# A change to a kernel

A Trainium2 kernel in Tile for eight cores. Each change is traced through the code before it is run; then its result is given, and at the end why.

## The kernel

This version passes the check below. Parts that the changes do not touch are left out, as marked.

~~~python
import math
import numpy as np
import concourse.bass as bass
from concourse import mybir
from concourse.libnrt import ArmIdentity, logical_to_physical_core_id
from concourse.replica_groups import get_dma_mask_from_physical
F16 = mybir.dt.float16
F32 = mybir.dt.float32
BF16 = mybir.dt.bfloat16
I32 = mybir.dt.int32
ACT = mybir.ActivationFunctionType
ALU = mybir.AluOpType
GROUPS = [list(range(8))]
NB = 16
NT = 16
C = 128
H2 = 64
KW = 8
SLOTS = 17
LAND = 3
def input_shard_spec():
    return {}
class Buf:
    def __init__(self, tag, dt=None):
        self.tag, self.dt, self.left, self.t = tag, dt, 0, None
        self.free = 0.0
class Op:
    def __init__(self, eng, cost, fn, unit):
        self.eng, self.cost, self.fn, self.unit = eng, cost, fn, unit
        self.deps, self.bufs, self.end, self.lag = set(), [], None, None
class Sched:
    LAT = 0.25
    SAME = 0.12
    WIDE = {"x": BF16, "x2": BF16, "xT": BF16, "sq": BF16, "f": F16, "ig": F16, "sp": F16, "xh": F16, "t": F16, "rb": F16}
    def __init__(self, tc, pool):
        self.tc, self.pool, self.ops, self.unit, self.tags, self.hist = tc, pool, [], 0, {}, {}
    def tag(self, name, bufs, shape, dt, pool=None):
        self.tags[name] = [[0.0, (pool or self.pool).tile(shape, dt, name=f"{name}_{i}", tag=f"{name}_{i}", bufs=1)] for i in range(bufs)]
    def buf(self, tag):
        return Buf("F", self.WIDE[tag]) if tag in self.WIDE else Buf(tag)
    def key(self):
        return Buf(None)
    def rec(self, eng, cost, fn, reads, writes, hold=()):
        o = Op(eng, cost, fn, self.unit)
        norm = lambda z: z if isinstance(z, tuple) else (z, None)
        for kind, zs in ((0, reads), (1, writes)):
            for z in zs:
                b, part = norm(z)
                for q, k, p in self.hist.setdefault(id(b), []):
                    if (k or kind) and (p is None or part is None or p == part):
                        o.deps.add(q)
        for kind, zs in ((0, reads), (1, writes)):
            for z in zs:
                b, part = norm(z)
                self.hist[id(b)].append((o, kind, part))
                if b not in o.bufs:
                    o.bufs.append(b)
        for b in hold:
            if b not in o.bufs:
                o.bufs.append(b)
        for b in o.bufs:
            b.left += 1
        o.deps.discard(o)
        self.ops.append(o)
        return o
    def lat(self, d, o):
        return self.SAME if d.eng == o.eng else self.LAT
    def modulo(self, ops, period):
        inside = set(ops)
        tail, lead = {}, {}
# ... lines 71 to 86 left out
        busy, start, done = {}, {}, set()
        def clear(eng, t, c):
            a = t % period
            for x, y in busy.get(eng, ()):
                if a < y and x < a + c or a < y + period and x + period < a + c or a + period < y and x < a + period + c:
                    return False
            return True
# ... lines 94 to 116 left out
        todo = set(range(len(clusters)))
# ... lines 118 to 148 left out
    def order(self):
        groups = {}
        for o in self.ops:
            groups.setdefault(o.unit, []).append(o)
        full = [u for u in sorted(groups) if 0 <= u < NB]
        ref = groups[full[0]]
        load = {}
        for o in ref:
            load[o.eng] = load.get(o.eng, 0.0) + o.cost
        load.pop("D")
        period = max(load.values())
        start = None
        while start is None:
            period += 0.5
            start = self.modulo(ref, period)
        self.period = period
        when = {}
        for u in full:
            for o, m in zip(groups[u], ref):
                when[o] = start[m] + period * u
        for o in self.ops:
            if o not in when:
                base = 0.0 if o.unit < 0 else period * NB
                when[o] = max([base] + [when[d] + d.cost + 2 * self.lat(d, o) for d in o.deps])
        pos = {o: i for i, o in enumerate(self.ops)}
        return sorted(self.ops, key=lambda o: (when[o], pos[o]))
    def run(self):
        queue, order, free = self.order(), [], {}
        while queue:
            for i, o in enumerate(queue[:600]):
                want = [b for b in o.bufs if b.tag and b.t is None]
                if all(d.end is not None for d in o.deps) and all(
                    sum(z[0] is not None for z in self.tags[b.tag]) >= sum(c.tag == b.tag for c in want) for b in want
                ):
                    break
            else:
                raise RuntimeError("no step can run")
            del queue[i]
            order.append(o)
            s = free.get(o.eng, 0.0)
            for d in o.deps:
                s = max(s, d.end + self.lat(d, o))
            for b in want:
                slot = min((z for z in self.tags[b.tag] if z[0] is not None), key=lambda z: z[0])
                s = max(s, slot[0] + self.LAT)
                slot[0], b.slot = None, slot
                b.t = slot[1][:] if b.dt in (None, F16) else slot[1][:].bitcast(b.dt)
            free[o.eng] = s + (0.05 if o.eng == "D" else o.cost)
            o.end = s + o.cost
            for b in o.bufs:
                b.left -= 1
                b.free = max(b.free, o.end)
                if b.left == 0 and b.tag:
                    b.slot[0] = b.free
        self.total = max(o.end for o in order)
        for o in order:
            o.fn()
# ... lines 206 to 219 left out
def kernel(tc, ins, outs):
    nc = tc.nc
    V, S, G, T = nc.vector, nc.scalar, nc.gpsimd, nc.tensor
    out = outs[0]
    def tt(o, a, b, op=ALU.mult, eng=None):
        (eng or V).tensor_tensor(o, a, b, op)
    def ts(o, a, m, c, eng=None):
        (eng or V).tensor_scalar(o, a, m, c, ALU.mult, ALU.add)
    eye = np.eye(128)
# ... lines 229 to 232 left out
    phase_d = nc.inline_tensor(_phase_table(), "phase_tab")
    const_d = nc.inline_tensor(consts.astype(np.float16), "const_tab")
    mask_d = nc.inline_tensor(maskv, "mask_tab")
    rows_d = nc.dram_tensor("ln_rows", [NB + 2, 2 * NT, 128], F16)
    pid = nc.partition_id()
    xtok = ins["x"].rearrange("b h w c -> (b h w) c")
    xrows = ins["x"].rearrange("b h w c -> b (h w c)").rearrange("b (n f) -> b n f", f=2048)
    xhalo = ins["x"].rearrange("b h w c -> b (h w c)").rearrange("b (n t c) -> b n t c", t=8, c=128)
    hoff = nc.sync.snap((pid * 256 + 2047) % 2048)
    with tc.sbuf_pool(name="keep", bufs=1) as keep:
        tln = keep.tile([128, NB * NT, 128], F16, name="tln")
        tlh = keep.tile([128, 128], F16, name="tlh")
        stdv = keep.tile([128, NB, NT + 1], F32, name="stdv")
        cst = keep.tile([128, 512], F16, name="cst")
        eyeb = keep.tile([128, 128], BF16, name="eyeb")
        oneb = keep.tile([128, 1], BF16, name="oneb")
        mask = keep.tile([128, 1], F32, name="mask")
        wcn = keep.tile([128, 128], F32, name="wcn")
        vt = keep.tile([128, 128], F16, name="vt")
        bnv = keep.tile([128, 16], F32, name="bnv")
        gam = keep.tile([128, 2], BF16, name="gam")
        mine = keep.tile([128, 2], F32, name="mine")
        every = keep.tile([128, 8, 2], F32, name="every")
        eye16, neye, cen16, one16 = (cst[:, 128 * i : 128 * i + 128] for i in range(4))
        nc.sync.dma_start(out=cst[:], in_=const_d[:, :])
        nc.sync.dma_start(out=mask[:], in_=mask_d[bass.ds(pid, 1)].rearrange("o p f -> (o p) f"))
        nc.sync.dma_start(out=gam[:, 0:1], in_=ins["L0_ffn_gamma"].rearrange("(p o) -> p o", o=1))
        nc.sync.dma_start(out=gam[:, 1:2], in_=ins["L0_ffn_beta"].rearrange("(p o) -> p o", o=1))
        halfc = keep.tile([128, 1], F32, name="halfc")
        V.memset(halfc[:], 0.5)
        V.tensor_copy(eyeb[:], eye16)
        V.memset(oneb[:], 1.0 / 128)
        E_ = mybir.EngineType
        with (
            tc.sbuf_pool(name="par", bufs=1) as par,
            tc.psum_pool(name="psa", bufs=1) as psa,
            tc.psum_pool(name="psg", bufs=1) as psg,
            tc.sbuf_pool(name="wk", bufs=1) as wk,
            tc.psum_pool(name="psk", bufs=1) as psk,
            tc.manual_schedule(engines={E_.PE, E_.DVE, E_.Activation, E_.Pool, E_.SP}),
        ):
            if True:
                gr = psk.tile([128, 512], F32, name="gr")
                gs = psk.tile([128, 512], F32, name="gs")
                sc = Sched(tc, wk)
                sc.unit = -1
                rec = sc.rec
                sc.tag("pg", 2, [128, 8, 128], F32, psg)
                gk, parK = sc.key(), sc.key()
                ar = par.tile([128, SLOTS, H2], F16, name="ar")
                a2 = par.tile([128, SLOTS, H2], F16, name="a2")
                acr = par.tile([128, SLOTS, C], F16, name="acr")
                br = par.tile([128, SLOTS, H2], F16, name="br")
                bcr = par.tile([128, SLOTS, C], F16, name="bcr")
                wg = par.tile([128, 3, 128], F16, name="wg")
                brow = par.tile([1, 3, 128], F16, name="brow")
                wraw = par.tile([128, 5, 128], BF16, name="wraw")
                cenb = par.tile([128, 128], BF16, name="cenb")
                wtr = par.tile([128, 128], BF16, name="wtr")
                braw = par.tile([1, 3, 128], BF16, name="braw")
                eps8 = par.tile([128, 1], F32, name="eps8")
                flat = tln[:].rearrange("p a b -> p (a b)")
                pos = [flat.shape[1]]
                def scratch(parts, n, dt):
                    w_ = n * (2 if dt == F32 else 1)
                    pos[0] -= w_
                    v = flat[0:parts, pos[0] : pos[0] + w_]
                    return v.bitcast(dt) if dt != F16 else v
                s3 = lambda v: v.rearrange("p (a b) -> p a b", a=SLOTS)
                ph = scratch(113, SLOTS * 128, F16)
                cf = scratch(113, 256, BF16)
                cf16 = scratch(113, 256, F16)
                ap_ = s3(scratch(128, SLOTS * 256, F32))
                w1, w2, w3, w4 = (s3(scratch(128, SLOTS * H2, F32)) for _ in range(4))
                for i, n in enumerate(["L0_conv_Wf", "L0_conv_Wi", "L0_conv_Wd", "L0_ffn_W", "L0_ffn_V"]):
                    nc.scalar.dma_start(out=wraw[:, i], in_=ins[n][:, :])
                for i, n in enumerate(["L0_conv_bf", "L0_conv_bi", "L0_conv_bd"]):
                    nc.scalar.dma_start(out=braw[:, i], in_=ins[n].rearrange("(o f) -> o f", o=1))
                G.memset(cf, 0.0)
                V.memset(eps8[:], 1e-8)
                nc.scalar.dma_start(out=ph, in_=phase_d[:, bass.ds(nc.scalar.snap(pid * (SLOTS * 128)), SLOTS * 128)])
                for i, n in enumerate(["A", "B"]):
                    re = ins[f"L0_conv_{n}_real"].rearrange("c a b -> (a b) c")
                    im = ins[f"L0_conv_{n}_imag"].rearrange("c a b -> (a b) c")
                    o = 128 * i
                    nc.gpsimd.dma_start(out=cf[0:49, o : o + 64], in_=re)
                    nc.gpsimd.dma_start(out=cf[0:49, o + 64 : o + 128], in_=im)
                    nc.gpsimd.dma_start(out=cf[64:113, o : o + 64], in_=im)
                    nc.gpsimd.dma_start(out=cf[64:113, o + 64 : o + 128], in_=re)
                ld = sc.key()
                rec("D", 4.0, lambda: None, [], [ld])
                wK = sc.key()
                pw = sc.buf("pg")
                pwf = lambda: pw.t[:].rearrange("p a b -> p (a b)")
                def prep():
                    V.tensor_copy(cenb[:], cen16)
                    V.tensor_scalar(brow[:, 0], braw[:, 0], 2.0, None, ALU.add)
                    V.tensor_copy(brow[:, 1:3], braw[:, 1:3])
                ck = sc.key()
                rec("V", 0.3, prep, [ld], [wK, ck])
                def wmm():
                    T.matmul(pwf()[:, 0:384], cenb[:], wraw[:, 0:3].rearrange("p a b -> p (a b)"), start=True, stop=True)
                    T.matmul(pwf()[:, 512:640], wraw[:, 3], eyeb[:], start=True, stop=True)
                    T.matmul(pwf()[:, 640:768], wraw[:, 4], eyeb[:], start=True, stop=True)
                rec("PE", 0.6, wmm, [ck], [pw])
                def wcopy():
                    V.tensor_copy(wg[:].rearrange("p a b -> p (a b)"), pwf()[:, 0:384])
                    V.tensor_copy(wtr[:], pwf()[:, 512:640])
                    V.tensor_copy(vt[:], pwf()[:, 640:768])
                rec("V", 0.9, wcopy, [pw], [wK])
                pw2 = sc.buf("pg")
                pwf2 = lambda: pw2.t[:].rearrange("p a b -> p (a b)")
                rec("PE", 0.3, lambda: T.matmul(pwf2()[:, 0:128], wtr[:], cenb[:], start=True, stop=True), [wK], [pw2])
                rec("V", 0.2, lambda: V.tensor_copy(wcn[:], pwf2()[:, 0:128]), [pw2], [])
                def cfix():
                    V.tensor_copy(cf16, cf)
                    for i in range(2):
                        o = 128 * i
                        ts(cf16[64:113, o + 64 : o + 128], cf[64:113, o + 64 : o + 128], -1.0, 0.0)
                cK, aK = sc.key(), sc.key()
                rec("V", 0.4, cfix, [ld], [cK])
                for s0 in range(0, SLOTS, 4):
                    n = min(4, SLOTS - s0)
                    pa = sc.buf("pg")
                    paf = lambda pa=pa: pa.t[:].rearrange("p a b -> p (a b)")
                    def pmm(s0=s0, n=n, paf=paf):
                        for j in range(n):
                            T.matmul(
                                paf()[:, 256 * j : 256 * j + 256],
                                ph[:, (s0 + j) * 128 : (s0 + j + 1) * 128],
                                cf16,
                                start=True,
                                stop=True,
                            )
# ... lines 367 to 382 left out
                rec("V", 0.7, lambda: V.tensor_scalar(w2, w2, 1e-8, None, ALU.add), [k2, k3], [k2])
                rec("V", 7.0, lambda: V.reciprocal(w2, w2), [k2], [k2])
                rec("V", 1.2, lambda: V.scalar_tensor_tensor(w3, w2, 0.95, w3, ALU.mult, ALU.mult), [k2, k3], [k3])
                rec("S", 1.0, lambda: S.activation(w4, w3, ACT.Square), [k3], [k4])
                rec("V", 1.2, lambda: V.scalar_tensor_tensor(a2[:], w1, 2.0, w4, ALU.mult, ALU.mult), [k1, k4], [(parK, 0)])
# ... lines 388 to 405 left out
                lead = [None]
                def sums(src, xsq, n, ex, s0, tot):
                    pst = sc.buf("pst")
                    def mm():
                        for j in range(n):
                            T.matmul(pst.t[:, j : j + 1], src.t[:, j], oneb[:], start=True, stop=True)
                            T.matmul(pst.t[:, n + j : n + j + 1], xsq.t[:, j], oneb[:], start=True, stop=True)
# ... lines 413 to 423 left out
                def rstd(n, eps, ex, std_out=None):
# ... lines 425 to 467 left out
                    rec("V", 0.13, lambda: V.tensor_copy(rt.t[:], pv()), [prt], [rt])
                    dk = sc.key()
                    rec("D", 1.8, lambda: nc.sync.dma_start(out=rows_d[row], in_=rt.t[:]), [rt], [dk])
                    return row, dk
                def scale(row, dk, s0, n, src, dst, dkey):
                    rb = sc.buf("rb")
                    rd = rec(
# ... lines 475 to 487 left out
                    return rb, rd
                def group(idx, bs):
                    sc.unit = idx
                    n = 1 if bs[0] is None else NT
# ... lines 492 to 504 left out
                def front(b, ex, s, tot):
# ... lines 506 to 521 left out
                    sums(xT, xq, nt, ex, s * nt, tot)
                    return xT
                def loads(b, x, after=()):
                    def loadh():
                        for bb in range(NB):
                            nc.sync.dma_start(
                                out=x.t[8 * bb : 8 * bb + 8, 0],
                                in_=xhalo[bb, bass.ds(hoff, 1)].rearrange("o t c -> (o t) c"),
                            )
                    def loadx():
                        nc.sync.dma_start(
                            out=x.t[:].rearrange("p t c -> p (t c)"),
                            in_=xrows[b, bass.ds(pid * 128, 128), :],
                        )
                    rec("D", 2.8, loadh if b is None else loadx, list(after), [x])
# ... lines 537 to 547 left out
                    def gram():
                        for j in range(NT):
                            fl = dict(start=b == 0 and j == 0, stop=b == NB - 1 and j == NT - 1)
                            T.matmul(gr[:, 0:128], tok.t[:, j], tok.t[:, j], **fl)
                            T.matmul(gs[:, 0:1], tok.t[:, j], one16[:, 0:1], **fl)
                    rec("PE", 1.6, gram, [tok, gk], [gk])
                def mid(b, s, xT, row, dk, ex, tot):
# ... lines 555 to 558 left out
                    R = slice(0, nt)
                    PR = slice(NT, NT + 1) if halo else slice(0, NT)
# ... lines 561 to 569 left out
                    def gate(gi, dst, fn):
                        for k, j0, m in blocks:
                            pg = sc.buf("pg")
                            def mm(j0=j0, m=m, pg=pg):
                                if fn is not None:
                                    for q in range(0, m, 4):
# ... lines 576 to 613 left out
                    def P():
                        return sc.buf("P")
                    def pop(o, a, c, op=ALU.mult, extra=None):
                        pa = a.t[:, R] if False else None
                        ga = (lambda: a.t[:, R]) if isinstance(a, Buf) else a
                        gc = (lambda: c.t[:, R]) if isinstance(c, Buf) else c
                        rd = [z for z in (a, c) if isinstance(z, Buf)] + (extra or [])
                        rec("V", 0.602 * fc, lambda: tt(o.t[:, R], ga(), gc(), op), rd, [o])
                    def pts(o, a, m_, c_):
                        rec("V", 0.335 * fc, lambda: ts(o.t[:, R], a.t[:, R], m_, c_), [a], [o])
                    def sq(src, scale, bias=None):
                        o = P()
                        kw = {"bias": halfc[:]} if bias else {"scale": scale}
                        rec("S", 0.947 * fc, lambda: S.activation(o.t[:, R], src.t[:, R], ACT.Square, **kw), [src], [o])
                        return o
                    def swapmul(o, coef, src, eng, cr, rd):
                        E = V if eng == "V" else G
                        c = (0.602 if eng == "V" else 2.07) * fc
                        rec(eng, c, lambda: E.tensor_tensor(o.t[:, R, lo], coef()[:, cr, lo], src.t[:, R, hi], ALU.mult), rd, [(o, 0)])
                        rec(eng, c, lambda: E.tensor_tensor(o.t[:, R, hi], coef()[:, cr, hi], src.t[:, R, lo], ALU.mult), rd, [(o, 1)])
                    def two(ap):
                        return ap.unsqueeze(2).to_broadcast([128, nt, 2, 64])
                    def v4(t):
                        return t[:, R].rearrange("p t (k c) -> p t k c", k=2)
                    def full(eng, o, fa, fb, rd, op=ALU.mult):
                        E = V if eng == "V" else G
                        c = (1.135 if eng == "V" else 4.0) * fc
                        rec(eng, c, lambda: E.tensor_tensor(v4(o.t), fa(), fb(), op), rd, [o])
                    u = ig
                    p2 = sc.buf("t")
                    swapmul(p2, lambda: bcr, xh, "G", PR, [xh, bK])
                    full("V", xh, lambda: v4(xh.t), lambda: two(br[:, PR]), [xh, bK])
                    full("V", xh, lambda: v4(xh.t), lambda: v4(p2.t), [xh, p2], ALU.add)
                    full("G", u, lambda: v4(sp.t), lambda: v4(ig.t), [sp, ig])
                    h = math.sqrt(0.5)
# ... lines 649 to 664 left out
                    U = c1
# ... lines 666 to 705 left out
                    for k, j0, m in blocks:
                        pg = sc.buf("pg")
                        def mm(j0=j0, m=m, pg=pg):
                            for j in range(m):
                                terms = [(x2, eyeb[:]), (w, eye16), (f, neye), (u, eye16), (g2, eye16)]
                                for i, (tl, idn) in enumerate(terms):
                                    T.matmul(pg.t[:, j], tl.t[:, j0 + j], idn, start=i == 0, stop=i == 4)
# ... lines 713 to 738 left out
                gsb = keep.tile([128, 128], F32, name="gsb")
                sc.unit = NB
                rec("V", 0.3, lambda: (V.tensor_copy(gsb[:], gr[:, 0:128]), V.tensor_copy(mine[:, 0:1], gs[:, 0:1])), [gk], [])
                sc.run()
        with tc.psum_pool(name="psb", bufs=1) as psb:
            wcT32 = keep.tile([128, 128], F32, name="wcT32")
            ey32 = keep.tile([128, 128], F32, name="ey32")
            pm = psb.tile([128, 512], F32, name="pm")
# ... lines 747 to 750 left out
            wgw = keep.tile([128, 128], F32, name="wgw")
            V.tensor_tensor_reduce(wgw[:], wcn[:], pm[:, 384:512], 1.0, 0.0, ALU.mult, ALU.add, mine[:, 1:2])
            V.tensor_copy(every[:, 0], mine[:])
            with tc.collective(replica_groups=GROUPS, shared_outs=[every[:]], sems=1) as cc:
                (recv,) = cc.sems
                cc.remote_dma_broadcast_einops(every[:], mine[:], remote_sem=recv, repeat="R p f -> S p R f")
                cc.wait_inc(recv, 16, acquire=[every[:]])
            tot = bnv[:, 0:2]
            V.tensor_reduce(tot, every[:].rearrange("p r f -> p f r"), mybir.AxisListType.X, ALU.add)
# ... lines 760 to 772 left out
            ws = keep.tile([128, 128], F32, name="ws")
            V.tensor_scalar(ws[:], wcn[:], s_, None, ALU.mult)
            T.transpose(pm[:, 256:384], ws[:], ey32[:])
            wst = keep.tile([128, 128], F16, name="wst")
            V.tensor_copy(wst[:], pm[:, 256:384])
        outv = out.rearrange("b h w c -> b (h w c)").rearrange("b (r p q f) -> r q p b f", r=8, p=128, q=4)
        with (
            tc.sbuf_pool(name="ph2", bufs=1) as ph2,
            tc.psum_pool(name="psr", bufs=1) as psr,
        ):
            land = [ph2.tile([128, 7, 4, 512], BF16, name=f"land{i}") for i in range(LAND)]
            yc = [0]
            def step(g, y, k, warm):
                yc[0] += 1
                pr = psr.tile([128, 4, 128], F32, name=f"pr{yc[0]}", tag=f"pr{g % 2}", bufs=2)
                bs = slice(4 * g, 4 * g + 4)
                view = tln[:].rearrange("p (b t) q -> p b t q", t=NT)
                if warm:
                    hv = tlh[:].rearrange("p (b t) -> p b t", t=8)
                    T.matmul(pr[:, :, 1:128], wst[:], view[:, bs, 8 + k, 0:127], start=True, stop=False)
                    T.matmul(pr[:, :, 1:128], vt[:], y[:, :, 1:128], start=False, stop=True)
                    T.matmul(pr[:, :, 0:1], wst[:], hv[:, bs, k : k + 1], start=True, stop=False)
                    T.matmul(pr[:, :, 0:1], vt[:], y[:, :, 0:1], start=False, stop=True)
                else:
                    T.matmul(pr[:], wst[:], view[:, bs, k, :], start=True, stop=False)
                    T.matmul(pr[:], vt[:], y[:], start=False, stop=True)
                yn = ph2.tile([128, 4, 128], F16, name=f"y{yc[0]}", tag=f"y{g % 2}", bufs=4)
                S.activation(yn[:], pr[:], ACT.Sigmoid, bias=shift)
                return yn
            nchunk = 0
            for pair in range(2):
                ys = {}
                for g in (2 * pair, 2 * pair + 1):
                    y = ph2.tile([128, 4, 128], F16, name=f"yi{g}", tag=f"y{g % 2}", bufs=4)
                    V.memset(y[:], 0.5)
                    ys[g] = y
                for k in range(KW):
                    for g in ys:
                        ys[g] = step(g, ys[g], k, True)
                for g in ys:
                    V.tensor_scalar(ys[g][:, :, 0:1], ys[g][:, :, 0:1], mask[:], None, ALU.mult)
                obs = {}
                for k in range(NT):
                    for g in ys:
                        if k % 4 == 0:
                            obs[g] = ph2.tile([128, 4, 4, 128], BF16, name=f"ob{g}_{k}", tag="ob", bufs=4)
                        y = ys[g] = step(g, ys[g], k, False)
                        yc[0] += 1
                        py = psr.tile([128, 4, 128], F32, name=f"py{yc[0]}", tag="py", bufs=2)
                        pl = psr.tile([128, 4, 128], F32, name=f"pl{yc[0]}", tag="pl", bufs=2)
                        for i in range(4):
                            b = 4 * g + i
                            T.matmul(py[:, i], y[:, i], eye16, start=True, stop=True)
                            T.matmul(pl[:, i], tln[:, b * NT + k], eye16, start=True, stop=True)
                        tmp = ph2.tile([128, 4, 128], F32, name=f"tm{yc[0]}", tag="tm", bufs=2)
                        S.copy(tmp[:], py[:])
                        for i in range(4):
                            b = 4 * g + i
                            V.scalar_tensor_tensor(
                                obs[g][:, i, k % 4], pl[:, i], stdv[:, b, k : k + 1], tmp[:, i], ALU.mult, ALU.add
                            )
                    if k % 4 == 3:
                        for g in ys:
                            q = k // 4
                            ob = obs[g]
                            lt = land[nchunk % LAND]
                            nchunk += 1
                            src = ob[:].rearrange("p b k c -> p b (k c)")
                            with tc.collective(
                                replica_groups=GROUPS, shared_outs=[lt[:]], sems=1, alternate_barrier_sems=True
                            ) as cc:
                                (recv,) = cc.sems
                                for arm in tc.SwitchCoreId([mybir.EngineType.Pool], n=128):
                                    r = arm.logical % 8
                                    base = arm.logical - r
                                    root = logical_to_physical_core_id(base)
                                    if r:
                                        cc.remote_dma(
                                            lt[:, r - 1],
                                            src,
                                            remote_sem=recv,
                                            pid=ArmIdentity(root, n=128).pa.pnc,
                                            routing_id=ArmIdentity(root, n=128).pa.rid,
                                            dma_engine_mask=get_dma_mask_from_physical(arm.pa.phys, root),
                                        )
                                    else:
                                        cc.wait_entry_barrier(synchronizes=[])
                                        inc = sum(
                                            bin(
                                                get_dma_mask_from_physical(
                                                    logical_to_physical_core_id(base + z), arm.pa.phys
                                                )
                                            ).count("1")
                                            for z in range(1, 8)
                                        )
                                        cc.wait_inc(recv, inc, acquire=[lt[:]])
                            with tc.If(pid == 0):
                                bs = slice(4 * g, 4 * g + 4)
                                nc.sync.dma_start(out=outv[0, q, :, bs, :], in_=src)
                                for r in range(1, 8):
                                    nc.sync.dma_start(out=outv[r, q, :, bs, :], in_=lt[:, r - 1])
~~~

## The check

Each version is built for the chip and then run in the instruction-level simulator with its race detector on. The run must end, and the outputs must be finite and agree with the reference within bounds. A version can fail by a data race, a semaphore race, a deadlock, NaN or inf, wrong values, a read of memory that it has not written, or a refusal by the build. The simulator fills memory that was never written with NaN and refuses most reads of bytes that still belong to an earlier tile. Tile gives a tile its slot at its first write; tiles of one tag take their slots in the order in which the code first writes them, while other ready work may be reordered; a deadlock over slots is found when the kernel is built.

## Change 1, to the kernel above

~~~diff
--- before.py
+++ after.py
@@ -18,6 +18,7 @@
 KW = 8
 SLOTS = 17
 LAND = 3
+PARTS = [[2, 2, 4, 4, 4], [4] * 4, [4] * 4, [4] * 4]
 def input_shard_spec():
     return {}
 class Buf:
@@ -31,6 +32,7 @@
 class Sched:
     LAT = 0.25
     SAME = 0.12
+    WINDOW = 50.0
     WIDE = {"x": BF16, "x2": BF16, "xT": BF16, "sq": BF16, "f": F16, "ig": F16, "sp": F16, "xh": F16, "t": F16, "rb": F16}
     def __init__(self, tc, pool):
         self.tc, self.pool, self.ops, self.unit, self.tags, self.hist = tc, pool, [], 0, {}, {}
@@ -168,29 +170,104 @@
                 when[o] = start[m] + period * u
         for o in self.ops:
             if o not in when:
-                base = 0.0 if o.unit < 0 else period * NB
+                base = {-2: 0.0, -1: 30.0}.get(o.unit, period * NB)
                 when[o] = max([base] + [when[d] + d.cost + 2 * self.lat(d, o) for d in o.deps])
+        self.when = when
         pos = {o: i for i, o in enumerate(self.ops)}
         return sorted(self.ops, key=lambda o: (when[o], pos[o]))
-    def run(self):
-        queue, order, free = self.order(), [], {}
+    def feasible(self, queue):
+        have = {k: len(v) for k, v in self.tags.items()}
+        left, done, out, top = {}, set(), [], 0.0
+        queue = list(queue)
         while queue:
-            for i, o in enumerate(queue[:600]):
-                want = [b for b in o.bufs if b.tag and b.t is None]
-                if all(d.end is not None for d in o.deps) and all(
-                    sum(z[0] is not None for z in self.tags[b.tag]) >= sum(c.tag == b.tag for c in want) for b in want
-                ):
+            for i, o in enumerate(queue):
+                want = [b for b in o.bufs if b.tag and id(b) not in left]
+                if o.deps <= done and all(have[b.tag] >= sum(c.tag == b.tag for c in want) for b in want):
                     break
             else:
-                raise RuntimeError("no step can run")
+                raise RuntimeError("no order for the steps")
             del queue[i]
+            for b in o.bufs:
+                if b.tag:
+                    if id(b) not in left:
+                        left[id(b)] = b.left
+                        have[b.tag] -= 1
+                    left[id(b)] -= 1
+                    if left[id(b)] == 0:
+                        have[b.tag] += 1
+            done.add(o)
+            out.append(o)
+            top = self.when[o] = max(top, self.when[o])
+        return out
+    def safe(self, o, want, pending):
+        have = {b.tag: sum(z[0] is not None for z in self.tags[b.tag]) for b in want}
+        for b in want:
+            have[b.tag] -= 1
+        took, left = set(map(id, want)), {}
+        for p in pending:
+            if p is o:
+                return True
+            for b in p.bufs:
+                if b.tag in have:
+                    if b.t is None and id(b) not in took:
+                        took.add(id(b))
+                        have[b.tag] -= 1
+                        if have[b.tag] < 0:
+                            return False
+                    n = left[id(b)] = left.get(id(b), b.left) - 1
+                    if n == 0:
+                        have[b.tag] += 1
+        return True
+    def run(self):
+        queue, order, free = self.feasible(self.order()), [], {}
+        todo = {}
+        for o in queue:
+            todo.setdefault(o.eng, []).append(o)
+        now = 0.0
+        pending = list(queue)
+        while any(todo.values()):
+            best = None
+            edge = min(self.when[l[0]] for l in todo.values() if l) + self.WINDOW + now
+            for e, lst in todo.items():
+                f = free.get(e, 0.0)
+                cand = None
+                for o in lst[:120]:
+                    if self.when[o] > edge:
+                        break
+                    if any(d.end is None for d in o.deps):
+                        continue
+                    want = [b for b in o.bufs if b.tag and b.t is None]
+                    s = f
+                    for d in o.deps:
+                        s = max(s, d.end + self.lat(d, o))
+                    ok = True
+                    for b in want:
+                        av = sorted(z[0] for z in self.tags[b.tag] if z[0] is not None)
+                        k = sum(c.tag == b.tag for c in want)
+                        if len(av) < k:
+                            ok = False
+                            break
+                        s = max(s, av[k - 1] + self.LAT)
+                    if not ok or want and not self.safe(o, want, pending):
+                        continue
+                    if cand is None or s < cand[0] - 0.05:
+                        cand = (s, o, want)
+                    if s <= f + 0.05:
+                        break
+                if cand and (best is None or cand[0] < best[0]):
+                    best = cand
+            if best is None:
+                now += 2.0
+                if now > 200:
+                    raise RuntimeError("no step can run")
+                continue
+            s, o, want = best
+            now = 0.0
+            todo[o.eng].remove(o)
+            pending.remove(o)
             order.append(o)
-            s = free.get(o.eng, 0.0)
-            for d in o.deps:
-                s = max(s, d.end + self.lat(d, o))
             for b in want:
                 slot = min((z for z in self.tags[b.tag] if z[0] is not None), key=lambda z: z[0])
-                s = max(s, slot[0] + self.LAT)
                 slot[0], b.slot = None, slot
                 b.t = slot[1][:] if b.dt in (None, F16) else slot[1][:].bitcast(b.dt)
             free[o.eng] = s + (0.05 if o.eng == "D" else o.cost)
@@ -254,10 +331,10 @@
         mine = keep.tile([128, 2], F32, name="mine")
         every = keep.tile([128, 8, 2], F32, name="every")
         eye16, neye, cen16, one16 = (cst[:, 128 * i : 128 * i + 128] for i in range(4))
-        nc.sync.dma_start(out=cst[:], in_=const_d[:, :])
-        nc.sync.dma_start(out=mask[:], in_=mask_d[bass.ds(pid, 1)].rearrange("o p f -> (o p) f"))
-        nc.sync.dma_start(out=gam[:, 0:1], in_=ins["L0_ffn_gamma"].rearrange("(p o) -> p o", o=1))
-        nc.sync.dma_start(out=gam[:, 1:2], in_=ins["L0_ffn_beta"].rearrange("(p o) -> p o", o=1))
+        nc.scalar.dma_start(out=cst[:], in_=const_d[:, :])
+        nc.scalar.dma_start(out=mask[:], in_=mask_d[bass.ds(nc.scalar.snap(pid), 1)].rearrange("o p f -> (o p) f"))
+        nc.scalar.dma_start(out=gam[:, 0:1], in_=ins["L0_ffn_gamma"].rearrange("(p o) -> p o", o=1))
+        nc.scalar.dma_start(out=gam[:, 1:2], in_=ins["L0_ffn_beta"].rearrange("(p o) -> p o", o=1))
         halfc = keep.tile([128, 1], F32, name="halfc")
         V.memset(halfc[:], 0.5)
         V.tensor_copy(eyeb[:], eye16)
@@ -275,7 +352,7 @@
                 gr = psk.tile([128, 512], F32, name="gr")
                 gs = psk.tile([128, 512], F32, name="gs")
                 sc = Sched(tc, wk)
-                sc.unit = -1
+                sc.unit = -2
                 rec = sc.rec
                 sc.tag("pg", 2, [128, 8, 128], F32, psg)
                 gk, parK = sc.key(), sc.key()
@@ -300,27 +377,28 @@
                     return v.bitcast(dt) if dt != F16 else v
                 s3 = lambda v: v.rearrange("p (a b) -> p a b", a=SLOTS)
                 ph = scratch(113, SLOTS * 128, F16)
-                cf = scratch(113, 256, BF16)
+                nat = par.tile([64, 4, 113], BF16, name="nat")
                 cf16 = scratch(113, 256, F16)
                 ap_ = s3(scratch(128, SLOTS * 256, F32))
                 w1, w2, w3, w4 = (s3(scratch(128, SLOTS * H2, F32)) for _ in range(4))
+                nc.scalar.dma_start(out=ph, in_=phase_d[:, bass.ds(nc.scalar.snap(pid * (SLOTS * 128)), SLOTS * 128)])
                 for i, n in enumerate(["L0_conv_Wf", "L0_conv_Wi", "L0_conv_Wd", "L0_ffn_W", "L0_ffn_V"]):
                     nc.scalar.dma_start(out=wraw[:, i], in_=ins[n][:, :])
                 for i, n in enumerate(["L0_conv_bf", "L0_conv_bi", "L0_conv_bd"]):
                     nc.scalar.dma_start(out=braw[:, i], in_=ins[n].rearrange("(o f) -> o f", o=1))
-                G.memset(cf, 0.0)
+                V.memset(nat[:], 0.0)
                 V.memset(eps8[:], 1e-8)
-                nc.scalar.dma_start(out=ph, in_=phase_d[:, bass.ds(nc.scalar.snap(pid * (SLOTS * 128)), SLOTS * 128)])
-                for i, n in enumerate(["A", "B"]):
-                    re = ins[f"L0_conv_{n}_real"].rearrange("c a b -> (a b) c")
-                    im = ins[f"L0_conv_{n}_imag"].rearrange("c a b -> (a b) c")
-                    o = 128 * i
-                    nc.gpsimd.dma_start(out=cf[0:49, o : o + 64], in_=re)
-                    nc.gpsimd.dma_start(out=cf[0:49, o + 64 : o + 128], in_=im)
-                    nc.gpsimd.dma_start(out=cf[64:113, o : o + 64], in_=im)
-                    nc.gpsimd.dma_start(out=cf[64:113, o + 64 : o + 128], in_=re)
-                ld = sc.key()
-                rec("D", 4.0, lambda: None, [], [ld])
+                ld, nk = sc.key(), sc.key()
+                def kernels():
+                    for i, n in enumerate(["A", "B"]):
+                        re = ins[f"L0_conv_{n}_real"].rearrange("c a b -> c (a b)")
+                        im = ins[f"L0_conv_{n}_imag"].rearrange("c a b -> c (a b)")
+                        nc.sync.dma_start(out=nat[:, 2 * i, 0:49], in_=re)
+                        nc.sync.dma_start(out=nat[:, 2 * i, 64:113], in_=im)
+                        nc.sync.dma_start(out=nat[:, 2 * i + 1, 0:49], in_=im)
+                        nc.sync.dma_start(out=nat[:, 2 * i + 1, 64:113], in_=re)
+                rec("D", 6.0, kernels, [], [nk])
+                rec("D", 6.0, lambda: None, [], [ld])
                 wK = sc.key()
                 pw = sc.buf("pg")
                 pwf = lambda: pw.t[:].rearrange("p a b -> p (a b)")
@@ -344,13 +422,15 @@
                 pwf2 = lambda: pw2.t[:].rearrange("p a b -> p (a b)")
                 rec("PE", 0.3, lambda: T.matmul(pwf2()[:, 0:128], wtr[:], cenb[:], start=True, stop=True), [wK], [pw2])
                 rec("V", 0.2, lambda: V.tensor_copy(wcn[:], pwf2()[:, 0:128]), [pw2], [])
-                def cfix():
-                    V.tensor_copy(cf16, cf)
-                    for i in range(2):
-                        o = 128 * i
-                        ts(cf16[64:113, o + 64 : o + 128], cf[64:113, o + 64 : o + 128], -1.0, 0.0)
                 cK, aK = sc.key(), sc.key()
-                rec("V", 0.4, cfix, [ld], [cK])
+                rec("V", 0.2, lambda: V.tensor_scalar(nat[:, 1::2, 64:113], nat[:, 1::2, 64:113], -1.0, None, ALU.mult), [nk], [nk])
+                pn = sc.buf("pg")
+                pnv = lambda: pn.t[:].rearrange("p a b -> p (a b)").bitcast(BF16)[0:113, 0:256]
+                def flip():
+                    for k in range(4):
+                        T.transpose(pnv()[:, 64 * k : 64 * k + 64], nat[:, k], eyeb[0:64, 0:64])
+                rec("PE", 0.4, flip, [nk], [pn])
+                rec("V", 0.2, lambda: V.tensor_copy(cf16, pnv()), [pn], [cK])
                 for s0 in range(0, SLOTS, 4):
                     n = min(4, SLOTS - s0)
                     pa = sc.buf("pg")
@@ -523,11 +603,10 @@
                     return xT
                 def loads(b, x, after=()):
                     def loadh():
-                        for bb in range(NB):
-                            nc.sync.dma_start(
-                                out=x.t[8 * bb : 8 * bb + 8, 0],
-                                in_=xhalo[bb, bass.ds(hoff, 1)].rearrange("o t c -> (o t) c"),
-                            )
+                        nc.sync.dma_start(
+                            out=x.t[:, 0],
+                            in_=xhalo[:, bass.ds(hoff, 1)].rearrange("b o t c -> b (o t) c"),
+                        )
                     def loadx():
                         nc.sync.dma_start(
                             out=x.t[:].rearrange("p t c -> p (t c)"),
@@ -637,8 +716,16 @@
                         return t[:, R].rearrange("p t (k c) -> p t k c", k=2)
                     def full(eng, o, fa, fb, rd, op=ALU.mult):
                         E = V if eng == "V" else G
-                        c = (1.135 if eng == "V" else 4.0) * fc
-                        rec(eng, c, lambda: E.tensor_tensor(v4(o.t), fa(), fb(), op), rd, [o])
+                        halves = [R] if eng == "V" or halo else [slice(0, 8), slice(8, 16)]
+                        for k, h_ in enumerate(halves):
+                            c = (1.135 if eng == "V" else 4.05 / len(halves)) * fc
+                            rec(
+                                eng,
+                                c,
+                                lambda h_=h_: E.tensor_tensor(v4(o.t)[:, h_], fa()[:, h_], fb()[:, h_], op),
+                                rd,
+                                [(o, k)] if len(halves) > 1 else [o],
+                            )
                     u = ig
                     p2 = sc.buf("t")
                     swapmul(p2, lambda: bcr, xh, "G", PR, [xh, bK])
@@ -775,20 +862,20 @@
             T.transpose(pm[:, 256:384], ws[:], ey32[:])
             wst = keep.tile([128, 128], F16, name="wst")
             V.tensor_copy(wst[:], pm[:, 256:384])
-        outv = out.rearrange("b h w c -> b (h w c)").rearrange("b (r p q f) -> r q p b f", r=8, p=128, q=4)
+        outv = out.rearrange("b h w c -> b (h w c)").rearrange("b (r p k c) -> r p b k c", r=8, p=128, k=NT)
         with (
             tc.sbuf_pool(name="ph2", bufs=1) as ph2,
             tc.psum_pool(name="psr", bufs=1) as psr,
         ):
             land = [ph2.tile([128, 7, 4, 512], BF16, name=f"land{i}") for i in range(LAND)]
-            yc = [0]
-            def step(g, y, k, warm):
+            yc, nchunk = [0], [0]
+            view = tln[:].rearrange("p (b t) q -> p b t q", t=NT)
+            hv = tlh[:].rearrange("p (b t) -> p b t", t=8)
+            def step(g, hf, y, k, warm):
                 yc[0] += 1
-                pr = psr.tile([128, 4, 128], F32, name=f"pr{yc[0]}", tag=f"pr{g % 2}", bufs=2)
-                bs = slice(4 * g, 4 * g + 4)
-                view = tln[:].rearrange("p (b t) q -> p b t q", t=NT)
+                pr = psr.tile([128, 2, 128], F32, name=f"pr{yc[0]}", tag=f"pr{hf}", bufs=2)
+                bs = slice(4 * g + 2 * hf, 4 * g + 2 * hf + 2)
                 if warm:
-                    hv = tlh[:].rearrange("p (b t) -> p b t", t=8)
                     T.matmul(pr[:, :, 1:128], wst[:], view[:, bs, 8 + k, 0:127], start=True, stop=False)
                     T.matmul(pr[:, :, 1:128], vt[:], y[:, :, 1:128], start=False, stop=True)
                     T.matmul(pr[:, :, 0:1], wst[:], hv[:, bs, k : k + 1], start=True, stop=False)
@@ -796,78 +883,74 @@
                 else:
                     T.matmul(pr[:], wst[:], view[:, bs, k, :], start=True, stop=False)
                     T.matmul(pr[:], vt[:], y[:], start=False, stop=True)
-                yn = ph2.tile([128, 4, 128], F16, name=f"y{yc[0]}", tag=f"y{g % 2}", bufs=4)
+                yn = ph2.tile([128, 2, 128], F16, name=f"y{yc[0]}", tag=f"y{hf}", bufs=6)
                 S.activation(yn[:], pr[:], ACT.Sigmoid, bias=shift)
                 return yn
-            nchunk = 0
-            for pair in range(2):
-                ys = {}
-                for g in (2 * pair, 2 * pair + 1):
-                    y = ph2.tile([128, 4, 128], F16, name=f"yi{g}", tag=f"y{g % 2}", bufs=4)
-                    V.memset(y[:], 0.5)
-                    ys[g] = y
+            def ship(g, k0, n, ob):
+                lt = land[nchunk[0] % LAND]
+                nchunk[0] += 1
+                src = ob[:, :, 0:n].rearrange("p b k c -> p b (k c)")
+                lv = lt[:, :, :, 0 : n * 128]
+                with tc.collective(replica_groups=GROUPS, shared_outs=[lt[:]], sems=1, alternate_barrier_sems=True) as cc:
+                    (recv,) = cc.sems
+                    for arm in tc.SwitchCoreId([mybir.EngineType.Pool], n=128):
+                        r = arm.logical % 8
+                        base = arm.logical - r
+                        root = logical_to_physical_core_id(base)
+                        if r:
+                            cc.remote_dma(
+                                lv[:, r - 1],
+                                src,
+                                remote_sem=recv,
+                                pid=ArmIdentity(root, n=128).pa.pnc,
+                                routing_id=ArmIdentity(root, n=128).pa.rid,
+                                dma_engine_mask=get_dma_mask_from_physical(arm.pa.phys, root),
+                            )
+                        else:
+                            cc.wait_entry_barrier(synchronizes=[])
+                            inc = sum(
+                                bin(
+                                    get_dma_mask_from_physical(logical_to_physical_core_id(base + z), arm.pa.phys)
+                                ).count("1")
+                                for z in range(1, 8)
+                            )
+                            cc.wait_inc(recv, inc, acquire=[lt[:]])
+                with tc.If(pid == 0):
+                    bs = slice(4 * g, 4 * g + 4)
+                    nc.sync.dma_start(out=outv[0, :, bs, k0 : k0 + n].rearrange("p b k c -> p b (k c)"), in_=src)
+                    for r in range(1, 8):
+                        nc.sync.dma_start(
+                            out=outv[r, :, bs, k0 : k0 + n].rearrange("p b k c -> p b (k c)"), in_=lv[:, r - 1]
+                        )
+            for g in range(4):
+                ys = []
+                for hf in range(2):
+                    y = ph2.tile([128, 2, 128], F16, name=f"yi{g}_{hf}", tag=f"y{hf}", bufs=6)
+                    G.memset(y[:], 0.5)
+                    ys.append(y)
                 for k in range(KW):
-                    for g in ys:
-                        ys[g] = step(g, ys[g], k, True)
-                for g in ys:
-                    V.tensor_scalar(ys[g][:, :, 0:1], ys[g][:, :, 0:1], mask[:], None, ALU.mult)
-                obs = {}
-                for k in range(NT):
-                    for g in ys:
-                        if k % 4 == 0:
-                            obs[g] = ph2.tile([128, 4, 4, 128], BF16, name=f"ob{g}_{k}", tag="ob", bufs=4)
-                        y = ys[g] = step(g, ys[g], k, False)
-                        yc[0] += 1
-                        py = psr.tile([128, 4, 128], F32, name=f"py{yc[0]}", tag="py", bufs=2)
-                        pl = psr.tile([128, 4, 128], F32, name=f"pl{yc[0]}", tag="pl", bufs=2)
+                    for hf in range(2):
+                        ys[hf] = step(g, hf, ys[hf], k, True)
+                for hf in range(2):
+                    V.tensor_scalar(ys[hf][:, :, 0:1], ys[hf][:, :, 0:1], mask[:], None, ALU.mult)
+                k0 = 0
+                for n in PARTS[g]:
+                    ob = ph2.tile([128, 4, 4, 128], BF16, name=f"ob{g}_{k0}", tag="ob", bufs=4)
+                    for k in range(k0, k0 + n):
+                        py = psr.tile([128, 4, 128], F32, name=f"py{g}_{k}", tag="py", bufs=2)
+                        pl = psr.tile([128, 4, 128], F32, name=f"pl{g}_{k}", tag="pl", bufs=2)
+                        for hf in range(2):
+                            ys[hf] = step(g, hf, ys[hf], k, False)
                         for i in range(4):
-                            b = 4 * g + i
-                            T.matmul(py[:, i], y[:, i], eye16, start=True, stop=True)
-                            T.matmul(pl[:, i], tln[:, b * NT + k], eye16, start=True, stop=True)
-                        tmp = ph2.tile([128, 4, 128], F32, name=f"tm{yc[0]}", tag="tm", bufs=2)
+                            T.matmul(pl[:, i], tln[:, (4 * g + i) * NT + k], eye16, start=True, stop=True)
+                        for i in range(4):
+                            T.matmul(py[:, i], ys[i // 2][:, i % 2], eye16, start=True, stop=True)
+                        tmp = ph2.tile([128, 4, 128], F32, name=f"tm{g}_{k}", tag="tm", bufs=2)
                         S.copy(tmp[:], py[:])
                         for i in range(4):
                             b = 4 * g + i
                             V.scalar_tensor_tensor(
-                                obs[g][:, i, k % 4], pl[:, i], stdv[:, b, k : k + 1], tmp[:, i], ALU.mult, ALU.add
+                                ob[:, i, k - k0], pl[:, i], stdv[:, b, k : k + 1], tmp[:, i], ALU.mult, ALU.add
                             )
-                    if k % 4 == 3:
-                        for g in ys:
-                            q = k // 4
-                            ob = obs[g]
-                            lt = land[nchunk % LAND]
-                            nchunk += 1
-                            src = ob[:].rearrange("p b k c -> p b (k c)")
-                            with tc.collective(
-                                replica_groups=GROUPS, shared_outs=[lt[:]], sems=1, alternate_barrier_sems=True
-                            ) as cc:
-                                (recv,) = cc.sems
-                                for arm in tc.SwitchCoreId([mybir.EngineType.Pool], n=128):
-                                    r = arm.logical % 8
-                                    base = arm.logical - r
-                                    root = logical_to_physical_core_id(base)
-                                    if r:
-                                        cc.remote_dma(
-                                            lt[:, r - 1],
-                                            src,
-                                            remote_sem=recv,
-                                            pid=ArmIdentity(root, n=128).pa.pnc,
-                                            routing_id=ArmIdentity(root, n=128).pa.rid,
-                                            dma_engine_mask=get_dma_mask_from_physical(arm.pa.phys, root),
-                                        )
-                                    else:
-                                        cc.wait_entry_barrier(synchronizes=[])
-                                        inc = sum(
-                                            bin(
-                                                get_dma_mask_from_physical(
-                                                    logical_to_physical_core_id(base + z), arm.pa.phys
-                                                )
-                                            ).count("1")
-                                            for z in range(1, 8)
-                                        )
-                                        cc.wait_inc(recv, inc, acquire=[lt[:]])
-                            with tc.If(pid == 0):
-                                bs = slice(4 * g, 4 * g + 4)
-                                nc.sync.dma_start(out=outv[0, q, :, bs, :], in_=src)
-                                for r in range(1, 8):
-                                    nc.sync.dma_start(out=outv[r, q, :, bs, :], in_=lt[:, r - 1])
+                    ship(g, k0, n, ob)
+                    k0 += n
~~~

### Trace

1. Hunks in order.
   - `PARTS` and `WINDOW` constants: chunk sizes for each group, and a scheduling horizon.
   - `order`: unit -2 has base 0, unit -1 has base 30. New `feasible` and `safe`, and a rewritten `run`: the emission order of all phase-1 steps and the slots in `self.tags`.
   - Four constant loads (`cst`, `mask`, `gam`) move from the sync to the scalar queue.
   - `cf` scratch removed, `nat` [64,4,113] BF16 added. The kernel coefficients load by sync, are transposed on PE into a `pg` tile and copied to `cf16`.
   - `loadh`: sixteen DMAs become one.
   - `full`: Pool work is split in two token halves with key parts 0 and 1.
   - Phase 2: `outv` layout, `pr` and `y` tiles per half group, `G.memset`, groups run one at a time, `ship` with 17 chunks, partial views of `land`.

2. New emission loop. Does it ever reach `raise RuntimeError("no step can run")`?
   - `feasible` emits a topological order in which each step finds its slots, and makes `when` monotone by `top = self.when[o] = max(top, self.when[o])`.
   - In `run`, `pending` keeps that order and each `todo[e]` is its restriction to one engine. So `pending[0]` is first in its list and has the smallest `when`, inside `edge`.
   - A step that takes slots early must pass `safe`, which replays all pending steps before it with its slots already gone and returns False on `have[b.tag] < 0`. The pending order therefore likely stays feasible.
   - For `pending[0]`, `safe` returns True at once. Whenever steps remain, one can likely run. What also stays open is whether `feasible` succeeds, which depends partly on `sums`, `front`, `gate` and `mid` lines left out.

3. Slots in the new loop. A slot is returned only when `b.left == 0`, that is, after the last user is emitted. `o.fn()` runs afterwards in `order`, with `b.t` fixed per buffer. The next owner's first write is thus emitted after the last access of the old owner. Tile derives the semaphores from that order on tiles made with `bufs=1`. No slot cycle can form, because every wait points backwards in emission.

4. Does the wider reordering let a batch write `tln` over the scratch tail while parameters still use it?
   - Scratch now takes 2176 + 256 + 8704 + 4·2176 = 19840 of 32768 elements, starting at 12928. It was 12672, so the area shrinks. Batch 6 (12288 to 14335) is the first to overlap.
   - Parameter steps have base 0 and printed costs such as 7.0 and 1.2. An unemitted parameter step holds `edge` at most at its own `when` + 50.
   - Batch 6, in unit 3, stands at three periods or later. The period is at least the heaviest engine load, and the printed vector, scalar and Pool costs per batch are already many microseconds.
   - `modulo` and part of the parameter chain are left out, so the margin is not exact, but nothing printed brings batch 6 forward that far.

5. Coefficients.
   - `V.memset(nat[:], 0.0)` is issued before `kernels` runs in `sc.run()`, so Tile orders the DMAs behind it. The key `nk` orders DMA, negate and transposes.
   - For i=0: block 0 holds re at 0:49 and im at 64:113; block 1 holds im at 0:49 and re at 64:113, negated by `nat[:, 1::2, 64:113]`.
   - Transposed, block k goes to columns 64k: columns 0–63 have re above im, columns 64–127 have im above -re. The old `cfix` result is the same. i=1 fills 128–255 alike.
   - Rows 49–63 come out zero from the memset, so nothing unwritten reaches the 113-row contraction.

6. Are the transposes legal? Each takes in [64,113] BF16 with identity `eyeb[0:64, 0:64]` and gives [113,64]. The output view is BF16, 256 × 2 = 512 bytes, in the first bank of the `pg` tile. The Trainium skill's PSUM page says a transpose writes the input dtype uncast, and 2-byte elements go in pairs; unit step, even count 64 and start 128k bytes place each element right. VectorE reads 2-byte PSUM data legally and writes `cf16` in SBUF. `eyeb` is written before the run.

7. Does moving the loads off the Pool queue need a cast? The DMA page ties casting to GpSimd. `x` and `wraw` are BF16 and already load by sync and scalar, so those inputs are BF16. The dtype of `L0_conv_A_real` is not printed. If it follows the rest, `nc.sync.dma_start(out=nat[:, 2 * i, 0:49], in_=re)` is a plain copy. A small doubt remains.

8. `loadh`. The destination is `x.t[:, 0]`, [128,128]; the source is [16, 8, 128] after `"b o t c -> b (o t) c"`. Both hold 16384 elements. In row-major order, destination partition 8·bb + t receives (bb, t), as the old loop gave for bb = 0, 7 and 15. Ranks differ; whether the builder takes this is not printed. The SBUF side keeps partitions in dim 0 alone, so the skill's warning about partition steps in a later dim does not apply as written.

9. `full` in halves. Parts 0 and 1 mean token halves here and channel halves in `swapmul`. Could a clash of meanings drop an order? For `full("G", u, ... sp ... ig)` the reads list `ig` without a part, which conflicts with every part, so the second half follows the first; data are elementwise on tokens 0:8 and 8:16. Later readers without a part depend on both. `swapmul(p2, ...)` writes a fresh buffer. The printed uses close; other Pool uses in the omitted lines are unseen.

10. Phase 2 storage.
    - PSUM tags `pr0`, `pr1`, `py`, `pl`, two each, one bank each: 8 banks, exactly full as before.
    - `y` falls from 2·4·1024 to 2·6·512 bytes.
    - Slots: in code order `y` of step k is last read by the next step and by the `py` matmul of k, so six buffers never block. `ob` releases after `ship`, with four slots.

11. Phase 2 values.
    - g=0, hf=1: `bs` is 2:4; `ys[i // 2][:, i % 2]` for i=3 gives half 1, item 1, batch 3. For g=3, hf=1, `bs` is 14:16.
    - The warm matmuls close columns 1:128 before column 0 starts, so the bank-wide bit clear harms no open sum.
    - Group 0 parts 2,2,4,4,4 sum to 16; k0 runs 0,2,4,8,12. `ob[:, i, k - k0]` is written for every k that `ob[:, :, 0:n]` ships.
    - `outv` now has k and c apart; 4q..4q+3 by 128 equals the old f of 512.

12. Collectives. There are 17 chunks and `land` index is 0,1,2,0,…; the last, 16, uses land 1. For n=2 senders write `lv[:, r - 1]`, columns 0:256, and the root reads the same `lv`, so old columns are not read. `inc` counts engines in the masks, not bytes, and 128 partitions remain the outer dim. `shared_outs=[lt[:]]` and the alternating entry barrier cover reuse as a whole tile. Pool now also does `G.memset` for each group; after group 0 it waits for old `y` slots, which PE, ACT and DVE work releases, and no send of an earlier chunk needs a later memset. No cycle.

13. Scalar-queue loads: `mask_d` uses `nc.scalar.snap(pid)`, matching the engine that issues it. Consumers are tracked tiles.

14. Weighing. No certain fault is found. Among the remaining doubts are builder acceptance of the unequal ranks in `loadh`, the dtype of the coefficients, and emission order over scratch. The riskiest new access is the early emission of slot takers, guarded by `if have[b.tag] < 0: return False`. The forecast is a pass.

Verdict before the run: it passes the check (chance of passing: 72 in 100).

### Result

The version was refused by the build.

~~~text
AssertionError: expected contiguous dims after the partition dim: ap=[[2048, 128], [512, 4], [1, 256]]
~~~

## Trying a fix

The message describes an operand with partition step 2048 and runs of 256 elements placed 512 apart. That is `src` for n=2: `ob` is [128, 4, 4, 128], so a row is 2048 elements, and `ob[:, :, 0:n]` takes 2·128 = 256 of each batch's 512. The line `PARTS = [[2, 2, 4, 4, 4], ...]` makes such chunks, and `cc.remote_dma` likely demands one contiguous block per partition. The target has the same slip: `lv = lt[:, :, :, 0 : n * 128]` gives steps [512, 4], [1, 256] under a row of 14336. This repair packs both sides and keeps the short chunks. Allocating `ob` with n tokens makes its batch step 128n, and taking the first 512n elements of each peer's 2048 packs `lv` alike, without extra copies or sends.

~~~diff
--- before.py
+++ after.py
@@ -891,5 +891,5 @@
                 nchunk[0] += 1
                 src = ob[:, :, 0:n].rearrange("p b k c -> p b (k c)")
-                lv = lt[:, :, :, 0 : n * 128]
+                lv = lt[:].rearrange("p r b f -> p r (b f)")[:, :, 0 : n * 512].rearrange("p r (b f) -> p r b f", b=4)
                 with tc.collective(replica_groups=GROUPS, shared_outs=[lt[:]], sems=1, alternate_barrier_sems=True) as cc:
                     (recv,) = cc.sems
@@ -936,5 +936,5 @@
                 k0 = 0
                 for n in PARTS[g]:
-                    ob = ph2.tile([128, 4, 4, 128], BF16, name=f"ob{g}_{k0}", tag="ob", bufs=4)
+                    ob = ph2.tile([128, 4, n, 128], BF16, name=f"ob{g}_{k0}", tag="ob", bufs=4)
                     for k in range(k0, k0 + n):
                         py = psr.tile([128, 4, 128], F32, name=f"py{g}_{k}", tag="py", bufs=2)
~~~

For n=2 both operands become [256, 4], [1, 256] after the partition dim, contiguous, with equal shapes; for n=4 nothing changes. `ob[:, i, k - k0]` still fills the whole tile, and the root reads the same `lv`. The tag `ob` now holds two sizes, and its slots take the larger, so space is unchanged. The build stopped before simulation, so a race, a wrong value or a refusal in later chunks may still show. A pass is more likely than not. Chance of passing: 77 in 100.

The patched version passed the check.

The pass confirms that dense operands are accepted and that no later check stops this version; the patched version was not run on a chip. It cures the fault for the check and gives up nothing: the two-token chunks stay and no order is added. The message names only the gapped `src`, which the `ob` hunk packs; both hunks ran together, so the run does not show that a gapped `lv` would be refused. No other printed place needs the repair.

## Why change 1 failed

The rule comes from the message alone: after the partition dim, the operand's dims must be contiguous. The refusing call is likely `cc.remote_dma`, traced before the local store; the message names none. Before the change each send took a whole `ob`, whose 4 runs of 512 join into 2048, as chunks with n=4 still do.

On a chip. The build refuses this version, so no program exists and nothing reaches a chip.

The trace in hindsight. The omission is in step 12; what it states about the data holds. It noted that "For n=2 senders write `lv[:, r - 1]`, columns 0:256", then tested stale columns, `inc` and reuse, and said "128 partitions remain the outer dim". It never wrote the strides of either `cc.remote_dma` operand, and so tacitly assumed that this call takes any free-dim layout. Step 11 handled `ob[:, :, 0:n]` only for which bytes are written.

The builder's rule was not printed before the run, but the printed code showed a newly gapped operand on a call that had received only dense ones.

Step 14 forecast a pass, which was false. It named the early emission of slot takers as the riskiest access, and the `loadh` ranks, the coefficient dtype and emission order over scratch as remaining doubts, and left out the gapped operand. The patched version keeps all of these as they stand, so none stops the check. The recounted totals (19840, 12928, 17 chunks, 8 banks) hold.

To carry over. When a change ships part of a tile through `cc.remote_dma`, write out the step and count of source and destination after the partition dim, at the smallest chunk. If the runs of an SBUF operand no longer join, as with 256 of every 512 here, expect this builder to refuse the operand.
